# A change to a kernel

A Trainium2 kernel in raw Bass. Each change is traced through the code before it is run; then its result is given, and at the end why.

## The inputs

The reference program's inputs, by name, type and shape:

~~~text
L0_attn_hidden_states: float32 [8, 256, 256]
L0_attn_w_qkv: float32 [256, 768]
L0_attn_b_qkv: float32 [768]
L0_attn_w_proj: float32 [256, 256]
L0_attn_b_proj: float32 [256]
L0_ffn_router_w: float32 [256, 64]
L0_ffn_router_bias: float32 [64]
L0_ffn_wg: float32 [64, 256, 64]
L0_ffn_wu: float32 [64, 256, 64]
L0_ffn_wd: float32 [64, 64, 256]
L0_ffn_swg: float32 [2, 256, 256]
L0_ffn_swu: float32 [2, 256, 256]
L0_ffn_swd: float32 [2, 256, 256]
L1_attn_W_in: float32 [9248, 256]
L1_attn_conv_w: float32 [512, 1, 4]
L1_attn_conv_b: float32 [512]
L1_attn_A_log: float32 [32]
L1_attn_D_param: float32 [512]
L1_attn_dt_bias: float32 [32]
L1_attn_W_out: float32 [256, 512]
L1_ffn_W0: float32 [1024, 256]
L1_ffn_bias0: float32 [1024]
L1_ffn_W1: float32 [256, 1024]
L1_ffn_bias1: float32 [256]
~~~

## The kernel

This version passes the check below. Parts that the changes do not touch are left out, as marked.

~~~python
from contextlib import ExitStack
import concourse.bass as bass
from concourse import mybir
F32 = mybir.dt.float32
F32R = mybir.dt.float32r
BF16 = mybir.dt.bfloat16
F16 = mybir.dt.float16
ALU = mybir.AluOpType
ACT = mybir.ActivationFunctionType
AX = mybir.AxisListType
P = 128
D = 256
KD = D // P
B, S = 8, 256
NT = B * S // P
TOK = B * S
EPS = 1e-5
NH, HD = 16, 16
NE, FE, TOPK = 64, 64, 4
ROUTED = NE * FE // P
SHARED = 4
WBLK = 3 * D
BIG = 3.0e38
SH, SHD, SN = 32, 16, 128
DI = SH * SHD
NC = DI // P
CHUNK = 512
NCH = TOK // CHUNK
TPC = CHUNK // P
# ... lines 30 to 33 left out
class Chip:
    def __init__(self, nc):
        self.nc, self.count = nc, 0
        self.bank, self.held, self.kept = 0, [[], []], 0
    def next_stage(self):
        self.bank = 1 - self.bank
        for sem in self.held[self.bank]:
# ... lines 41 to 46 left out
    def sem(self, name):
        self.count += 1
        held = self.held[self.bank]
        held.append(self.nc.alloc_semaphore(f"{name}_{self.count}", num=BANKS[self.bank][len(held)]))
        return held[-1]
# ... lines 52 to 54 left out
    def memory(self, ctx):
        def sb(name, shape, dt=F32):
            self.count += 1
            return ctx.enter_context(self.nc.sbuf_tensor(f"{name}_{self.count}", shape, dt))
        def pb(name, shape):
            self.count += 1
            return ctx.enter_context(self.nc.psum_tensor(f"{name}_{self.count}", shape, F32))
        return sb, pb
# ... lines 63 to 69 left out
def repeat(eng, times, body):
    body(0)
    with eng.Fori(1, times) as i:
        body(i)
def after(eng, sem, value):
    if not isinstance(value, int) or value > 0:
        eng.wait_ge(sem, value)
def flat(ap):
    return ap.rearrange("p a b -> p (a b)")
PAIRS = ((0, 2), (1, 1), (2, 0), (0, 1), (1, 0), (0, 0))
RUNS = (((0, 3, 0), (0, 3, 0)), ((3, 5, 0), (3, 5, 1)), ((5, 6, 0), (5, 6, 2)))
PARTS = 3
ALIBI = len(PAIRS) * HD
SHIFT = ALIBI + PARTS
STACK = SHIFT + PARTS
VW = 2 * HD
FRONT = NT // NCH
FSEQS = FRONT // 2
def stage_front(chip, x, xh, xl, ident, blank, vpad, qk_dram, stack, consts, ins):
    nc = chip.nc
    chip.next_stage()
    NB = 2 * KD
    STEPS = NCH * NB
    PARTBUFS = 3
    with ExitStack() as ctx:
        sb, pb = chip.memory(ctx)
# ... lines 96 to 108 left out
        parts = sb("parts", [P, PARTBUFS, PARTS, CHUNK], BF16)
        turned = [pb(f"turned{n}", [P, KD, S]) for n in range(2)]
        pq = [pb(f"pq{n}", [P, CHUNK]) for n in range(3)]
        pv = [pb(f"pv{n}", [P, D]) for n in range(2)]
# ... lines 113 to 121 left out
        qk_mid, qk_parts = chip.sem("qk_mid"), chip.sem("qk_parts")
        qk_stored = [chip.sem("qk_stored") for _ in range(PARTBUFS)]
        v_done, v_out, gaps_set = chip.sem("v_done"), chip.sem("v_out"), chip.sem("gaps_set")
        def tiles(g):
            return slice(g * FRONT, (g + 1) * FRONT)
# ... lines 127 to 133 stand in the diff
                sp.dma_start(x[:, tiles(0), :], ins["x"][:, tiles(0), :]).then_inc(x_in[0], 16)
                sp.dma_start(ident[:], ins["ident"]).then_inc(ident_in, 16)
                sp.dma_start(wraw[:], ins["wqkv"]).then_inc(raw_loaded, 16)
                sp.dma_start(bqk[:], ins["bqk"]).then_inc(loaded, 16)
                sp.dma_start(bv[:], ins["bv"]).then_inc(loaded, 16)
                for g in range(1, NCH):
                    sp.dma_start(x[:, tiles(g), :], ins["x"][:, tiles(g), :]).then_inc(x_in[g], 16)
                sp.dma_start(stack[ALIBI:, :, :, :, :], ins["alibi"]).then_inc(consts["loaded"], 16)
                for name in ("identb", "causal_add", "reach", "bproj", "wproj"):
                    sp.dma_start(consts[name][:], ins[name]).then_inc(consts["loaded"], 16)
                for n in range(STEPS):
# ... lines 145 to 152 stand in the diff
                        for u in range(FIRST_UNITS):
                            load_stack(sp, qk_dram, stack, consts["in_loaded"], u)
                for m in range(STEPS - PARTBUFS, STEPS):
                    sp.wait_ge(qk_stored[m % PARTBUFS], stored_until(m))
            @block.gpsimd
            def _(pool):
                chip.clear_old()
                link = linker(pool, pool_link)
                def deviations(g):
                    pool.wait_ge(var_ready, g + 1)
                    link(nc.gpsimd.tensor_tensor(rstd[:, tiles(g)], var[:, tiles(g)], power[:, tiles(g)], ALU.pow))
                    nc.gpsimd.tensor_tensor(shift[:, tiles(g)], negmean[:, tiles(g)], rstd[:, tiles(g)],
                                            ALU.mult).then_inc(rstd_ready, 1)
# ... lines 166 to 242 left out
                def take(n):
                    act.wait_ge(qk_done, n + 1)
                    if n >= 2:
                        act.wait_ge(qk_rest, n - 1)
                    if n >= PARTBUFS:
                        act.wait_ge(qk_stored[n % PARTBUFS], stored_until(n - PARTBUFS))
                    blk = n % NB
                    form = dict(bias=bqk_s[:, blk:blk + 1], scale=1.0 / HD if blk < KD else 1.0)
                    nc.scalar.activation(whole[:, n % 2, :], pq[n % 3][:], ACT.Identity, **form)
                    nc.scalar.activation(parts[:, n % PARTBUFS, split_order(n)[0], :], pq[n % 3][:], ACT.Identity,
                                         **form).then_inc(qk_whole, 1)
# ... lines 254 to 264 left out
            def _(dve):
# ... lines 266 to 288 left out
                def split(n):
                    high, mid, _ = (parts[:, n % PARTBUFS, m, :] for m in split_order(n))
                    dve.wait_ge(qk_whole, n + 1)
                    if n >= 2:
                        dve.wait_ge(qk_parts, n - 1)
                    nc.vector.tensor_tensor(rest[:, n % 2, :], whole[:, n % 2, :], high, ALU.subtract
                                            ).then_inc(qk_rest, 1)
                    dve.wait_ge(qk_rest, n + 1)
                    nc.vector.tensor_copy(mid, rest[:, n % 2, :]).then_inc(qk_mid, 1)
                def keep(t):
# ... lines 299 to 304 left out
                    for odd in range(2):
                        at = odd * (VW + HD)
# ... lines 307 to 329 left out
HALF = NH // 2
UNITS = 2 * B
QUADS = 4
HEADS = [2 * g + odd for odd in range(2) for g in range(QUADS)]
ROOM = 6
# ... lines 335 to 337 left out
S_BANKS, T_BANKS = 3, 2
# ... lines 339 to 341 left out
def load_stack(sp, qk_dram, stack, in_loaded, u):
    seq, k = u // 2, u % 2
# ... lines 344 to 352 stand in the diff
    chip.next_stage()
    STEPS = UNITS * HALF
    LOADS = 2 * len(RUNS)
    with ExitStack() as ctx:
        sb, pb = chip.memory(ctx)
# ... lines 358 to 372 left out
        loaded, in_loaded = consts["loaded"], consts["in_loaded"]
# ... lines 374 to 382 left out
        with nc.Block() as block:
# ... lines 384 to 522 left out
            def _(dve):
                def maxima(n):
# ... lines 525 to 529 left out
                    src, dst = ps[n % S_BANKS], masked[:, n % 2, :]
# ... lines 531 to 547 left out
                def add(seq):
                    dve.wait_ge(projected, seq + 1)
                    nc.vector.tensor_tensor(y[:, 2 * seq:2 * seq + 2, :], misc[:].rearrange("p (t n) -> p t n", n=D),
                                            bproj[:].unsqueeze(1).broadcast_to([P, 2, D]), ALU.add
                                            ).then_inc(y_ready, 1)
                dve.wait_ge(loaded, 6 * 16)
                for i in range(-LEAD * HALF, LAST_ADD + 1):
# ... lines 555 to 560 left out
                            invert(u, half)
                        normalise(u)
# ... lines 563 to 568 stand in the diff
BLANKS = SLOT_TILES // BLANK
QUAD = 4
NQ = SLOT_TILES // QUAD
COPIES = 3 * QUAD
DEEP = 3
# ... lines 574 to 595 stand in the diff
        wraw = sb("wraw", [P, KD, NE])
        wh = sb("wh", [P, KD, NE], F32R)
# ... lines 598 to 622 left out
        before = sb("before", [P, NE])
        own = sb("own", [P, 2])
        spot = sb("spot", [P, 3, NT, TOPK], U32)
        sraw = sb("sraw", [P, SHARED, WBLK])
        sh = sb("sh", [P, SHARED, WBLK], F32R)
        sl = sb("sl", [P, SHARED, WBLK], F32R)
        none = sb("none", [P, 1])
        gate = sb("gate", [P, 2, CHUNK])
        prod = sb("prod", [P, 2, CHUNK])
        hh = sb("hh", [P, 2, CHUNK], F32R)
        hl = sb("hl", [P, 2, CHUNK], F32R)
        ps = [pb(f"ranks{n}", [P, TB, NE]) for n in range(2)]
        pn = pb("counts", [P, CHUNK])
        pg = [pb(f"pg{n}", [P, CHUNK]) for n in range(2)]
        pu = pb("pu", [P, CHUNK])
        acc = [pb(f"acc{n}", [P, 2, D]) for n in range(2)]
# ... lines 639 to 650 left out
        s_loaded, none_set = chip.sem("s_loaded"), chip.sem("none_set")
        s_half, s_split = chip.sem("s_half"), chip.sem("s_split")
        gate_done, up_done, silu_done = chip.sem("gate_done"), chip.sem("up_done"), chip.sem("silu_done")
        prod_done, hi_done, lo_done = chip.sem("prod_done"), chip.sem("hi_done"), chip.sem("lo_done")
        down_done, y_out = chip.sem("down_done"), chip.sem("y_out")
        def tiles(g):
            return slice(g * TPC, (g + 1) * TPC)
        with nc.Block() as block:
# ... lines 659 to 678 left out
                def split(s):
                    pool.wait_ge(s_loaded, 16)
                    nc.gpsimd.tensor_tensor(sh[:, s, :], sraw[:, s, :], none[:].broadcast_to([P, WBLK]),
                                            ALU.add).then_inc(s_half, 1)
                    pool.wait_ge(s_half, s + 1)
                    nc.gpsimd.tensor_tensor(sl[:, s, :], sraw[:, s, :], sh[:, s, :].bitcast(F32),
                                            ALU.subtract).then_inc(s_split, 1)
# ... lines 686 to 701 left out
            def _(pe):
# ... lines 703 to 730 left out
                def rank(g):
# ... lines 732 to 735 left out
                    for j in range(g * TPC, (g + 1) * TPC):
                        for n in range(2):
                            to = max(j + 1 - n * TB, 0)
                            if to < TB:
                                last = nc.tensor.matmul(ps[n][:, to:, :], sums[:, 1, :],
                                                        chosen[:, j:j + 1, :].broadcast_to([P, TB - to, NE]),
                                                        start=(j == 0 and n == 1), stop=(j == (n + 1) * TB - 2),
                                                        skip_group_check=True)
# ... lines 744 to 757 left out
                def hidden(bank, s, col, c, done):
                    tok = bass.ts(c, CHUNK)
                    terms = [(w, a, k) for k in range(KD) for w, a in ((sh, xh), (sh, xl), (sl, xh))]
                    for m, (w, a, k) in enumerate(terms):
                        last = nc.tensor.matmul(bank[:], w[:, s, col + k * P:col + (k + 1) * P], a[:, k, tok],
                                                start=(m == 0), stop=(m == len(terms) - 1))
                    last.then_inc(done, 1)
                def down(c, s):
                    pe.wait_ge(lo_done, c * SHARED + (s + 1))
                    if s == 0:
                        after(pe, y_out, c)
                    for i in range(TPC):
                        for m, (a, w) in enumerate(((hh, sh), (hh, sl), (hl, sh))):
                            last = nc.tensor.matmul(acc[i // 2][:, i % 2, :], a[:, s % 2, i * P:(i + 1) * P],
                                                    w[:, s, 2 * D:3 * D], start=(s == 0 and m == 0 and i % 2 == 0),
                                                    stop=(s == SHARED - 1 and m == 2), skip_group_check=True)
                    last.then_inc(down_done, 1)
                def body(c):
                    first = isinstance(c, int)
                    for s in range(SHARED):
                        pe.wait_ge(s_split, s + 1)
                        if not (first and s < 2):
                            pe.wait_ge(silu_done, c * SHARED + (s - 1))
                        hidden(pg[s % 2], s, 0, c, gate_done)
                        after(pe, prod_done, c * SHARED + s)
                        hidden(pu, s, D, c, up_done)
                        if s:
# ... lines 785 to 795 stand in the diff
                    return nc.scalar.activation(dst, src, ACT.Identity, bias=shift[:, kind, i:i + 1],
                                                scale=rstd[:, kind, i:i + 1])
                def high_part(b):
                    act.wait_ge(xn_turned, b + 1)
                    nc.scalar.activation(xh[:, :, b * S:(b + 1) * S], turned[b % len(turned)],
                                         ACT.Copy).then_inc(hi_ready, 1)
# ... lines 802 to 806 left out
                for b in range(B):
                    if b % 2 == 0:
                        act.wait_ge(rstd_ready, OF_X * NCH + b // 2 + 1)
# ... lines 810 to 814 left out
                def take(c):
                    act.wait_ge(down_done, (c + 1) * SHARED)
                    for n in range(2):
                        last = nc.scalar.activation(y[:, c * TPC + 2 * n:c * TPC + 2 * n + 2, :], acc[n][:], ACT.Copy)
                    last.then_inc(y_out, 1)
                for n in range(STEPS):
# ... lines 821 to 823 left out
                    nc.scalar.activation(gate[:, n % 2, :], pg[n % 2][:], ACT.Silu).then_inc(silu_done, 1)
# ... lines 825 to 827 left out
                    nc.scalar.activation(hh[:, n % 2, :], prod[:, n % 2, :], ACT.Copy).then_inc(hi_done, 1)
                    if n == 1:
                        act.wait_ge(shifted, 1)
# ... lines 831 to 837 stand in the diff
                def statistics(src, kind, g):
                    for i in range(g * TPC, (g + 1) * TPC):
                        last = nc.vector.bn_stats(stats[:, kind, i, :], src[:, i, :])
# ... lines 841 to 852 left out
                def add(g):
                    dve.wait_ge(y_scaled, g + 1)
                    link(nc.vector.tensor_tensor(flat(x[:, tiles(g), :]), flat(x[:, tiles(g), :]),
                                                 flat(y[:, tiles(g), :]), ALU.add))
# ... lines 857 to 964 left out
                nc.vector.tensor_tensor(logit[:], logit[:], top[:].unsqueeze(2).broadcast_to([P, NT, NE]),
                                        ALU.subtract).then_inc(shifted, 1)
# ... lines 967 to 972 left out
                for n in range(3, STEPS):
                    step(n)
                    k = n - 3
                    if k < TOPK:
                        link(nc.vector.tensor_tensor(moved[:], place[:],
                                                     last4[:, :, k:k + 1].broadcast_to([P, NT, NE]), ALU.is_equal))
                        link(nc.vector.tensor_tensor(moved[:], moved[:], expd[:], ALU.mult))
# ... lines 980 to 986 stand in the diff
    with ExitStack() as ctx:
        sb, pb = chip.memory(ctx)
        xg = sb("xg", [P, DEEP, QUAD, D])
        xT = sb("xT", [P, 2, QUAD, D])
# ... lines 991 to 997 stand in the diff
        w_loaded = [chip.sem("w_loaded") for _ in range(NE // QUAD)]
        x_loaded = [chip.sem("x_loaded") for _ in range(DEEP)]
        y_stored = [chip.sem("y_stored") for _ in range(2)]
# ... lines 1001 to 1004 left out
        y_out = [chip.sem("y_out") for _ in range(KD)]
        def quad(dram, g):
            return dram[g * QUAD * P:(g + 1) * QUAD * P, :].rearrange("(p s) d -> p s d", s=QUAD)
        with nc.Block() as block:
            @block.gpsimd
            def _(pool):
# ... lines 1011 to 1013 left out
                for n in range(OVER):
                    if n >= COPIES and n % QUAD == 0:
                        pool.wait_ge(down_done, (NE + n - COPIES) // QUAD + 1)
# ... lines 1017 to 1020 left out
            def _(sp):
                def load(g):
                    sp.dma_start(xg[:, g % DEEP, :, :], quad(xs, g)).then_inc(x_loaded[g % DEEP], 16)
                def experts(q):
                    sp.dma_start(weights[:, q * QUAD:(q + 1) * QUAD, :], ins["expert_quads"][q, :, :, :]
                                 ).then_inc(w_loaded[q], 16)
# ... lines 1027 to 1033 stand in the diff
                for i in range(NQ + 2):
                    if i + DEEP < NQ:
# ... lines 1036 to 1041 left out
                for n in range(2):
                    sp.wait_ge(y_stored[n], NQ // 2 * 16)
            @block.tensor
            def _(pe):
# ... lines 1046 to 1076 left out
                def down(g):
                    pe.wait_ge(hid_done, g + 1)
                    if g >= 2:
                        for k in range(KD):
                            pe.wait_ge(y_out[k], g - 1)
                    for s in range(QUAD):
                        for k in range(KD):
                            side = slice(k * FE, (k + 1) * FE)
                            last = nc.tensor.matmul(py[g % 2][k][:, s, :], hT[side, g % 2, s * P:(s + 1) * P],
                                                    expert(g, s)[side, D:], start=True, stop=True)
                    last.then_inc(down_done, 1)
# ... lines 1088 to 1096 left out
            def _(act):
                def copy(g):
# ... lines 1099 to 1101 left out
                    nc.scalar.activation(xT[:, g % 2, 0:2, :], pt[0][:], ACT.Copy).then_inc(copied[0], 1)
                copy(0)
                for g in range(NQ + 1):
                    if g + 1 < NQ:
                        copy(g + 1)
                    if g < NQ:
# ... lines 1108 to 1110 left out
                        nc.scalar.activation(gate[FE:P, g % 2, :], pgu[g % 2][0:FE, :], ACT.Silu).then_inc(silu_done, 1)
                    if g >= 1:
# ... lines 1113 to 1119 stand in the diff
                def copy(g):
                    dve.wait_ge(turned, 2 * g + 2)
# ... lines 1122 to 1125 left out
                for g in range(NQ + 1):
                    if g + 1 < NQ:
                        copy(g + 1)
                    if g < NQ:
# ... lines 1130 to 1132 left out
                        for k in range(KD):
                            last = nc.vector.tensor_tensor(hT[k * FE:(k + 1) * FE, g % 2, :], gate[FE:P, g % 2, :],
                                                           pgu[g % 2][FE:P, :], ALU.mult)
                        last.then_inc(hid_done, 1)
                    if g >= 1:
# ... lines 1138 to 1149 stand in the diff
def stage_mid(chip, x, y, xh, xl, ys, moe, t, ident, ins):
    nc = chip.nc
# ... lines 1152 to 1157 stand in the diff
        stats = sb("stats", [P, MID_KINDS, NT, 6])
        small = sb("small", [P, 5, TPC])
# ... lines 1160 to 1169 left out
        conv = sb("conv", [P, NC, CHUNK // S, S])
        valT = sb("valT", [P, 2, CHUNK])
        gate = sb("gate", [P, 2, CHUNK])
# ... lines 1173 to 1177 left out
        pin = [pb(f"pin{n}", [P, CHUNK]) for n in range(3)]
        pv = [pb(f"pv{n}", [P, CHUNK]) for n in range(2)]
        pt = pb("pt", [P, NT, SH])
# ... lines 1181 to 1186 stand in the diff
        var_ready, rstd_ready = chip.sem("var_ready"), chip.sem("rstd_ready")
        y_scaled, xn_ready, xn_turned = chip.sem("y_scaled"), chip.sem("xn_ready"), chip.sem("xn_turned")
# ... lines 1189 to 1194 left out
        gate_stored = [chip.sem("gate_stored") for _ in range(2)]
# ... lines 1196 to 1201 stand in the diff
            return slice(g * TPC, (g + 1) * TPC)
# ... lines 1203 to 1207 left out
            return c * CONVS + (v // 2 + 1) * 2 * (TAPS - 1) - 1 + v % 2
# ... lines 1209 to 1214 stand in the diff
                def body(c):
                    for v in range(NC):
                        sp.wait_ge(taken, taken_by(c, NC + v))
                        sp.dma_start(t["gate"][v, :, bass.ts(c, CHUNK)], gate[:, v % 2, :]
# ... lines 1219 to 1223 left out
                for c in range(NCH):
                    sp.wait_ge(var_ready, MID_KINDS * c + OF_X + 1)
# ... lines 1226 to 1269 left out
            def _(pe):
# ... lines 1271 to 1279 left out
                parts = [(w, a, k) for k in range(KD) for w, a in ((wh, xh), (wh, xl), (wl, xh))]
# ... lines 1281 to 1293 left out
                def values(c, some):
                    for v in some:
# ... lines 1296 to 1300 left out
                        for n in range(TPC):
                            last = nc.tensor.transpose(pv[v % 2][:, n * P:(n + 1) * P],
                                                       valT[:, v % 2, n * P:(n + 1) * P], ident[:])
                        last.then_inc(val_turned, 1)
                def body(c):
                    project(c, range(CB_IN))
# ... lines 1307 to 1312 stand in the diff
                    body(c)
# ... lines 1314 to 1337 left out
            def _(act):
# ... lines 1339 to 1341 left out
                def scale_y(g):
                    act.wait_ge(rstd_ready, MID_KINDS * g + OF_Y + 1)
                    for i in range(g * TPC, (g + 1) * TPC):
                        last = scaled(y[:, i, :], y[:, i, :], OF_Y, i)
                    last.then_inc(y_scaled, 1)
# ... lines 1347 to 1356 left out
                def take(c, some):
                    for n in some:
                        blk = order(c)[n]
                        act.wait_ge(proj_done, c * CB_IN + n + 1)
                        src = pin[n % 3]
# ... lines 1362 to 1379 left out
                def silu(c, v):
# ... lines 1381 to 1385 left out
                    nc.scalar.activation(valT[:, v % 2, :], conv[:, v, :, :].rearrange("p b s -> p (b s)"),
                                         ACT.Silu).then_inc(silu_done, 1)
                def values(c, v):
# ... lines 1389 to 1397 stand in the diff
                    take(c, range(BETWEEN))
                    scale_y(c + 1)
                    take(c, range(BETWEEN, CB_IN))
# ... lines 1401 to 1416 left out
                nc.scalar.activation(flat(soft[:]), flat(soft[:]), ACT.Ln, bias=1.0).then_inc(soft_done, 1)
# ... lines 1418 to 1426 left out
                    values(LAST, v)
# ... lines 1428 to 1445 stand in the diff
                    link(last)
# ... lines 1447 to 1457 left out
                def add(g):
                    dve.wait_ge(y_scaled, g + 1)
                    link(nc.vector.tensor_tensor(flat(x[:, tiles(g), :]), flat(x[:, tiles(g), :]),
                                                 flat(y[:, tiles(g), :]), ALU.add))
                def low_parts(g):
                    for b in range(2 * g, 2 * g + 2):
                        dve.wait_ge(hi_ready, b + 1)
                        nc.vector.tensor_tensor(xl[:, :, b * S:(b + 1) * S], turned[b % 2][:],
                                                xh[:, :, b * S:(b + 1) * S].bitcast(F32),
                                                ALU.subtract).then_inc(lo_ready, 1)
                def convolve(c, first):
                    n = c * CONVS + first * (TAPS - 1)
                    dve.wait_ge(taken, taken_by(c, first + 1))
                    for k in range(TAPS - 2, -1, -1):
                        for v in (first, first + 1):
                            if k < TAPS - 2:
                                dve.wait_ge(conv_link, n - 1)
                            dst = conv[:, v, :, :]
# ... lines 1476 to 1491 stand in the diff
                        combine(c + 1)
                        statistics(y, OF_Y, c + 1)
# ... lines 1494 to 1509 left out
                nc.vector.tensor_scalar(t["negcum"][:], pcum, -1.0, None, ALU.mult)
                nc.vector.tensor_copy(t["rest"][:], prest)
# ... lines 1512 to 1519 stand in the diff
            "gate": chip.nc.dram_tensor("ssm_gate", (NC, P, TOK), F32).ap(),
            "valT": chip.nc.dram_tensor("ssm_val", (NC, P, TOK), F32).ap(),
            "x": chip.nc.dram_tensor("ssm_x", (P, NT, D), F32).ap(),
# ... lines 1523 to 1531 left out
BPC = CHUNK // S
KEEP = GROUPS + 2
CUMS = 5
EARLY = SH // 2
# ... lines 1536 to 1545 left out
        sb, pb = chip.memory(ctx)
# ... lines 1547 to 1559 left out
        gate = sb("gate", [P, 2, CHUNK])
        direct = sb("direct", [P, 2, CHUNK])
        late = sb("late", [P, SH - EARLY, KD * P])
# ... lines 1563 to 1567 left out
        py = [pb(f"py{n}", [P, CHUNK]) for n in range(2)]
# ... lines 1569 to 1639 left out
                def split(b, j):
                    i = b * PER + j
                    pool.wait_ge(w_loaded[i % 2], (i // 2 + 1) * 16)
                    if b:
                        pool.wait_ge(c_done, (b - 1) * BLK_STEPS + (NCH - 1) * PER + j + 1)
                    nc.gpsimd.tensor_tensor(wh[:, j, :], wraw[:, i % 2, :], none[:].broadcast_to([P, WCOL]),
                                            ALU.add).then_inc(w_half, 1)
                    pool.wait_ge(w_half, i + 1)
                    nc.gpsimd.tensor_tensor(wl[:, j, :], wraw[:, i % 2, :], wh[:, j, :].bitcast(F32),
                                            ALU.subtract).then_inc(w_split, 1)
# ... lines 1650 to 1840 left out
                def take(m):
                    b, c = m // NCH, m % NCH
                    cols = slice(c * CHUNK, (c + 1) * CHUNK)
                    dve.wait_ge(y_done, 2 * m + 2)
                    dve.wait_ge(gate_loaded[m % 2], (m // 2 + 1) * 32)
                    nc.vector.scalar_tensor_tensor(direct[:, m % 2, :], direct[:, m % 2, :], skip[:, b:b + 1],
                                                   py[m % 2][:], ALU.mult, ALU.add).then_inc(z_half, 1)
                    dve.wait_ge(z_half, m + 1)
                    nc.vector.tensor_tensor(out[:, b, cols], direct[:, m % 2, :], gate[:, m % 2, :],
                                            ALU.mult).then_inc(z_out, 1)
# ... lines 1851 to 1886 left out
        sb, pb = chip.memory(ctx)
# ... lines 1888 to 1905 left out
        acc = [pb(f"acc{n}", [P, 2, D]) for n in range(2)]
# ... lines 1907 to 1916 left out
        down_done, y_half, y_out = chip.sem("down_done"), chip.sem("y_half"), chip.sem("y_out")
# ... lines 1918 to 1983 left out
                def down(g, n):
                    m = g * NFH + n
                    pe.wait_ge(hid_done, m + 1)
                    if n == 0 and g:
                        pe.wait_ge(y_half, g)
                    for i in range(TPC):
                        for j, w in enumerate((wh, wl)):
                            last = nc.tensor.matmul(acc[i // 2][:, i % 2, :], hid[:, m % DEEP_HID, i * P:(i + 1) * P],
                                                    w[:, n, D:2 * D], start=(n == 0 and j == 0 and i % 2 == 0),
                                                    stop=(n == NFH - 1 and j == 1), skip_group_check=True)
                    last.then_inc(down_done, 1)
# ... lines 1995 to 2008 left out
                def take(b):
                    act.wait_ge(projected, b + 1)
                    nc.scalar.activation(y[:, 2 * b:2 * b + 2, :], po[b % 2][:], ACT.Copy).then_inc(y_in, 1)
# ... lines 2012 to 2014 left out
                def scale_y(kind, g, half, done):
                    act.wait_ge(rstd_ready, until(kind, g))
                    for i in range(g * TPC + 2 * half, g * TPC + 2 * half + 2):
                        last = scaled(y[:, i, :], y[:, i, :], kind, i)
                    last.then_inc(done, 1)
# ... lines 2020 to 2088 left out
                def add(g, scaled):
                    dve.wait_ge(scaled, 2 * (g + 1))
                    return nc.vector.tensor_tensor(flat(x[:, tiles(g), :]), flat(x[:, tiles(g), :]),
                                                   flat(y[:, tiles(g), :]), ALU.add)
                def hidden(g, n):
                    m = g * NFH + n
                    dve.wait_ge(gelu_done, m + 1)
                    if m >= DEEP_HID:
                        dve.wait_ge(down_done, m - DEEP_HID + 1)
                    nc.vector.tensor_copy(hid[:, m % DEEP_HID, :], act16[:, n % 2, :]).then_inc(hid_done, 1)
# ... lines 2099 to 2131 left out
def program(nc, io):
    with ExitStack() as mem:
        chip = Chip(nc)
        x = mem.enter_context(nc.sbuf_tensor("x", [P, NT, D], F32))
        y = mem.enter_context(nc.sbuf_tensor("y", [P, NT, D], F32))
        ident = mem.enter_context(nc.sbuf_tensor("ident", [P, P], F32))
        xs = nc.dram_tensor("slots_in", (SLOT_ROWS, D), F32).ap()
        ys = nc.dram_tensor("slots_out", (SLOT_ROWS, D), F32).ap()
        xs_clear = chip.kept_sem("xs_clear")
        sb, _ = chip.memory(mem)
        moe = {
            "slots": sb("slots", [P, NT, TOPK], U32),
            "share": sb("share", [P, NT, TOPK]),
# ... lines 2145 to 2151 stand in the diff
        with ExitStack() as att:
            sb, _ = chip.memory(att)
            vpad = sb("vpad", [P, NT, NH * VW])
            stack = sb("stack", [STACK, ROOM, 2, HALF, S], BF16)
            consts = {
# ... lines 2157 to 2159 left out
                "causal_add": sb("mask", [P, P], BF16),
                "reach": sb("reach", [P, 2 * P]),
# ... lines 2162 to 2177 stand in the diff
    return [start ** (i + 1) for i in range(n)]
def layouts(a):
# ... lines 2180 to 2209 left out
    for shared in ("swg", "swu"):
        sh = a["L0_ffn_" + shared].reshape(2, KD, P, SHARED // 2, P).transpose(2, 0, 3, 1, 4)
# ... lines 2212 to 2215 left out
    down = a["L0_ffn_wd"].reshape(NE, FE, KD, P).transpose(0, 2, 1, 3)
# ... lines 2217 to 2221 left out
    first = np.arange(NE, dtype=np.float32) * P
# ... lines 2223 to 2253 left out
    io = {}
    for name, v in arrays.items():
        io[name] = nc.dram_tensor(f"in_{name}", v.shape, mybir.dt.from_np(v.dtype), kind="ExternalInput").ap()
# ... lines 2257 to 2262 left out
~~~

## The check

Each version is built for the chip and then run in the instruction-level simulator with its race detector on. The run must end, and the outputs must be finite and agree with the reference within bounds. A version can fail by a data race, a semaphore race, a deadlock, NaN or inf, wrong values, a read of memory that it has not written, or a refusal by the build. The simulator fills memory that was never written with NaN and refuses most reads of bytes that still belong to an earlier tile.

## Change 1, to the kernel above

~~~diff
--- before.py
+++ after.py
@@ -127,7 +127,7 @@
         def split_order(n):
             return (0, 1, 2) if n % NB < KD else (2, 1, 0)
         def stored_until(n):
-            return (n // PARTBUFS + 1) * 16
+            return (n // PARTBUFS + 1) * FSEQS * 16
         with nc.Block() as block:
             @block.sync
             def _(sp):
@@ -145,8 +145,10 @@
                     c, blk = n // NB, n % NB
                     sp.wait_ge(qk_parts, n + 1)
                     side, k = blk // KD, blk % KD
-                    sp.dma_start(qk_dram[side, k, :, :, c * CHUNK:(c + 1) * CHUNK].rearrange("r p t -> p r t"),
-                                 parts[:, n % PARTBUFS, :, :]).then_inc(qk_stored[n % PARTBUFS], 16)
+                    for b in range(FSEQS):
+                        sp.dma_start(qk_dram[side, k, c * FSEQS + b, :, :, :].rearrange("r p l -> p r l"),
+                                     parts[:, n % PARTBUFS, :, b * S:(b + 1) * S]
+                                     ).then_inc(qk_stored[n % PARTBUFS], 16)
                     if n == NB + 1:
                         for m in range(NB - PARTBUFS, NB):
                             sp.wait_ge(qk_stored[m % PARTBUFS], stored_until(m))
@@ -344,9 +346,9 @@
     for side in range(2):
         for run in RUNS:
             r, z, at = run[side]
-            src = qk_dram[side, k, at:at + z - r, :, seq * S:(seq + 1) * S]
-            sp.dma_start(stack[r * HD:z * HD, u % ROOM, side, :, :],
-                         src.rearrange("r (c j) l -> (r c) j l", c=HD)).then_inc(in_loaded[u % ROOM], 16)
+            src = qk_dram[side, k, seq, at:at + z - r, :, :]
+            sp.dma_start(stack[r * HD:z * HD, u % ROOM, side, :, :].rearrange("p j l -> p (j l)"),
+                         src.rearrange("r (c j) l -> (r c) (j l)", c=HD)).then_inc(in_loaded[u % ROOM], 16)
 FILL_FIRST, FILL_AT = 7, 4
 def stage_attention(chip, vpad, qk_dram, stack, consts, y, ident, fill, ins):
     nc = chip.nc
@@ -563,6 +565,9 @@
                     if i % HALF == AT_ADD and u >= 2 and u % 2 == 0:
                         add(u // 2 - 1)
 OVER = NE
+LATE = 2
+NOW = NCH - LATE
+LATE_STEPS = SHARED * LATE
 SLOT_TILES = NE + OVER
 SLOT_ROWS = SLOT_TILES * P
 BLANK = 8
@@ -574,22 +579,22 @@
 WEXP = D + P
 U32 = mybir.dt.uint32
 I32 = mybir.dt.int32
-def stage_moe(chip, x, y, ident, xs, xs_clear, fill, ys, t, ins):
+def stage_moe(chip, front, spare, x, xh, xl, y, ident, xs, xs_clear, fill, ys, t, ins):
     with ExitStack() as room:
         sb, _ = chip.memory(room)
-        xh, xl = (sb(name, [P, KD, TOK], F32R) for name in ("xh", "xl"))
         rows = sb("rows", [P, NT, D])
         stage_route(chip, x, rows, xh, xl, y, ident, xs, xs_clear, fill, t, ins)
+    front.close()
     with ExitStack() as room:
         sb, _ = chip.memory(room)
         weights = sb("weights", [P, NE, WEXP])
-        stage_slots(chip, ident, xs, ys, weights, t, ins)
+        stage_slots(chip, spare, ident, xs, ys, weights, t, ins)
 def stage_route(chip, x, rows, xh, xl, y, ident, xs, xs_clear, fill, t, ins):
     nc = chip.nc
     chip.next_stage()
     TB = 8
     WBLK = 3 * D
-    STEPS = SHARED * NCH
+    STEPS = SHARED * NOW
     slots, share, owner = t["slots"], t["share"], t["owner"]
     with ExitStack() as ctx:
         sb, pb = chip.memory(ctx)
@@ -785,11 +790,11 @@
                             down(c, s - 1)
                         elif not first:
                             down(c - 1, SHARED - 1)
-                repeat(pe, NCH, body)
+                repeat(pe, NOW, body)
                 pe.wait_ge(owner_found, 1)
                 nc.tensor.matmul(pn[0:1, 2 * P:3 * P], own[:, 0:1], ident[:], start=True, stop=True,
                                  skip_group_check=True).then_inc(owner_turned, 1)
-                down(NCH - 1, SHARED - 1)
+                down(NOW - 1, SHARED - 1)
             @block.scalar
             def _(act):
                 def scaled(dst, src, kind, i):
@@ -831,7 +836,7 @@
                         nc.scalar.activation(flat(expd[:]), flat(logit[:]), ACT.Exp).then_inc(exp_done, 1)
                     if n % SHARED == 0 and n:
                         take(n // SHARED - 1)
-                take(NCH - 1)
+                take(NOW - 1)
             @block.vector
             def _(dve):
                 link = linker(dve, chain)
@@ -980,7 +985,7 @@
                         link(nc.vector.tensor_reduce(share[:, :, k], moved[:], AX.X, ALU.add))
                 dve.wait_ge(owner_turned, 1)
                 nc.vector.tensor_copy(owner[:], pn[0:1, 2 * P:3 * P]).then_inc(owner_out, 1)
-def stage_slots(chip, ident, xs, ys, weights, t, ins):
+def stage_slots(chip, spare, ident, xs, ys, weights, t, ins):
     nc = chip.nc
     chip.next_stage()
     owner = t["owner"]
@@ -991,7 +996,7 @@
         gate = sb("gate", [P, 2, QUAD * P])
         hT = sb("hT", [P, 2, QUAD * P])
         copies = sb("copies", [P, COPIES, WEXP])
-        yg = sb("yg", [P, 2, QUAD, D])
+        yg = [spare[:, n, 0:QUAD * D].rearrange("p (s d) -> p s d", d=D) for n in range(2)]
         pt = [pb(f"pt{n}", [P, 2, D]) for n in range(2)]
         pgu = [pb(f"pgu{n}", [P, QUAD * P]) for n in range(2)]
         py = [[pb(f"py{n}{k}", [P, QUAD, P]) for k in range(KD)] for n in range(2)]
@@ -1027,7 +1032,7 @@
                 def store(g):
                     for k in range(KD):
                         sp.wait_ge(y_out[k], g + 1)
-                    sp.dma_start(quad(ys, g), yg[:, g % 2, :, :]).then_inc(y_stored[g % 2], 16)
+                    sp.dma_start(quad(ys, g), yg[g % 2]).then_inc(y_stored[g % 2], 16)
                 for g in range(DEEP):
                     load(g)
                     experts(g)
@@ -1113,7 +1118,7 @@
                         act.wait_ge(down_done, g)
                         if g >= 3:
                             act.wait_ge(y_stored[(g - 1) % 2], (g - 1) // 2 * 16)
-                        nc.scalar.activation(yg[:, (g - 1) % 2, :, 0:P], py[(g - 1) % 2][0][:],
+                        nc.scalar.activation(yg[(g - 1) % 2][:, :, 0:P], py[(g - 1) % 2][0][:],
                                              ACT.Copy).then_inc(y_out[0], 1)
             @block.vector
             def _(dve):
@@ -1138,12 +1143,13 @@
                         dve.wait_ge(down_done, g)
                         if g >= 3:
                             dve.wait_ge(y_stored[(g - 1) % 2], (g - 1) // 2 * 16)
-                        nc.vector.tensor_copy(yg[:, (g - 1) % 2, :, P:D], py[(g - 1) % 2][1][:]).then_inc(y_out[1], 1)
+                        nc.vector.tensor_copy(yg[(g - 1) % 2][:, :, P:D], py[(g - 1) % 2][1][:]).then_inc(y_out[1], 1)
 TAPS = 4
 CB_IN = 2 * NC + 1
 BLOCKS = [b for v in range(NC) for b in (v, NC + v)] + [2 * NC]
 LAST_BLOCKS = [2 * NC] + list(range(2 * NC))
 BACK = 2 * TPC
+SCALE_AT = 4
 BETWEEN = 6
 MID_KINDS = 2
 OF_Y, OF_X = range(MID_KINDS)
@@ -1152,6 +1158,7 @@
     chip.next_stage()
     slots, share = moe["slots"], moe["share"]
     val = t["val"].rearrange("p v (t n) -> p v t n", n=P)
+    sh, sl, l_gate, prod, hh, hl = (t["late"][n] for n in ("sh", "sl", "gate", "prod", "hh", "hl"))
     with ExitStack() as ctx:
         sb, pb = chip.memory(ctx)
         back = sb("back", [P, BACK, TOPK, D])
@@ -1181,6 +1188,11 @@
         pcum = pin[0][:].rearrange("p (t h) -> p t h", h=SH)
         prest = pin[1][:, 0:B * SH].rearrange("p (b h) -> p b h", h=SH)
         pcT = [flat(bank[:])[0:SH, :] for bank in (turned[0], turned[1], pt, turned[0])]
+        pg, pu = pin[0:2], pin[2]
+        acc = [bank[:].rearrange("p (a d) -> p a d", d=D) for bank in pv]
+        conv_room = conv[:].rearrange("p v b s -> p (v b s)")
+        sraw = [conv_room[:, 0:WBLK], conv_room[:, WBLK:2 * WBLK], flat(valT[:])[:, 0:WBLK],
+                flat(gate[:])[:, 0:WBLK]]
         LAST = NCH - 1
         fetched = [chip.kept_sem("fetched") for _ in range(BACK)]
         added, chain, pool_link = chip.sem("added"), chip.sem("norm_chain"), chip.sem("pool_link")
@@ -1196,6 +1208,11 @@
         act_link, soft_done, ld_done = chip.sem("act_link"), chip.sem("soft_done"), chip.sem("ld_done")
         z_turned, sums_done = chip.sem("z_turned"), chip.sem("sums_done")
         cum_out, cum_stored, x_stored = chip.sem("cum_out"), chip.sem("cum_stored"), chip.sem("x_stored")
+        s_loaded = [chip.sem("s_loaded") for _ in range(2)]
+        s_half, s_split = chip.sem("s_half"), chip.sem("s_split")
+        l_gate_done, l_up_done, l_silu_done = chip.sem("l_gate_done"), chip.sem("l_up_done"), chip.sem("l_silu_done")
+        l_prod_done, l_hi_done, l_lo_done = chip.sem("l_prod_done"), chip.sem("l_hi_done"), chip.sem("l_lo_done")
+        l_down_done, l_out = chip.sem("l_down_done"), chip.sem("l_out")
         CONSTS = 4
         CONVS = NC * (TAPS - 1)
         def tiles(g):
@@ -1209,6 +1226,8 @@
         with nc.Block() as block:
             @block.sync
             def _(sp):
+                for s in range(SHARED):
+                    sp.dma_start(sraw[s], ins["shared_w"][:, s, :]).then_inc(s_loaded[min(s, 1)], 16)
                 sp.dma_start(wraw[:], ins["w_in"]).then_inc(raw_loaded, 16)
                 for dst, src in ((tri, "tri"), (chan, "chan"), (dt_bias, "dt_bias"), (rate, "rate_log")):
                     sp.dma_start(dst[:], ins[src]).then_inc(loaded, 16)
@@ -1307,6 +1326,37 @@
                     values(c, (0, 1))
                     turn(c + 1)
                     values(c, (2, 3))
+                def hidden(bank, s, col, c, done):
+                    terms = [(w, a, k) for k in range(KD) for w, a in ((sh, xh), (sh, xl), (sl, xh))]
+                    for m, (w, a, k) in enumerate(terms):
+                        last = nc.tensor.matmul(bank[:], w[:, s, col + k * P:col + (k + 1) * P],
+                                                a[:, k, c * CHUNK:(c + 1) * CHUNK],
+                                                start=(m == 0), stop=(m == len(terms) - 1))
+                    last.then_inc(done, 1)
+                def late_down(n):
+                    s = n % SHARED
+                    pe.wait_ge(l_lo_done, n + 1)
+                    if s == 0 and n:
+                        pe.wait_ge(l_out, n // SHARED)
+                    for i in range(TPC):
+                        for m, (a, w) in enumerate(((hh, sh), (hh, sl), (hl, sh))):
+                            last = nc.tensor.matmul(acc[i // 2][:, i % 2, :], a[:, i * P:(i + 1) * P],
+                                                    w[:, s, 2 * D:3 * D], start=(s == 0 and m == 0 and i % 2 == 0),
+                                                    stop=(s == SHARED - 1 and m == 2), skip_group_check=True)
+                    last.then_inc(l_down_done, 1)
+                def late_step(n):
+                    c, s = NOW + n // SHARED, n % SHARED
+                    pe.wait_ge(s_split, min(n, SHARED - 1) + 1)
+                    if n >= 2:
+                        pe.wait_ge(l_silu_done, n - 1)
+                    hidden(pg[n % 2], s, 0, c, l_gate_done)
+                    after(pe, l_prod_done, n)
+                    hidden(pu, s, D, c, l_up_done)
+                    if n:
+                        late_down(n - 1)
+                for n in range(LATE_STEPS):
+                    late_step(n)
+                late_down(LATE_STEPS - 1)
                 pe.wait_ge(split_done, 2)
                 turn(0)
                 for c in range(NCH - 1):
@@ -1389,9 +1439,35 @@
                     act.wait_ge(val_turned, c * NC + v + 1)
                     nc.scalar.activation(val[:, v, c * TPC:(c + 1) * TPC, :],
                                          pv[v % 2][:].rearrange("p (t n) -> p t n", n=P), ACT.Copy).then_inc(val_out, 1)
+                def split(s):
+                    act.wait_ge(s_loaded[min(s, 1)], 16 if s == 0 else (SHARED - 1) * 16)
+                    nc.scalar.activation(sh[:, s, :], sraw[s], ACT.Copy).then_inc(s_half, 1)
+                def late_step(n):
+                    act.wait_ge(l_gate_done, n + 1)
+                    if n:
+                        act.wait_ge(l_prod_done, n)
+                    nc.scalar.activation(l_gate[:], pg[n % 2][:], ACT.Silu).then_inc(l_silu_done, 1)
+                    act.wait_ge(l_prod_done, n + 1)
+                    if n:
+                        act.wait_ge(l_down_done, n)
+                    nc.scalar.activation(hh[:], prod[:], ACT.Copy).then_inc(l_hi_done, 1)
+                def late_out(m):
+                    c = NOW + m
+                    act.wait_ge(l_down_done, (m + 1) * SHARED)
+                    for n in range(2):
+                        last = nc.scalar.activation(y[:, c * TPC + 2 * n:c * TPC + 2 * n + 2, :], acc[n], ACT.Copy)
+                    last.then_inc(l_out, 1)
+                for s in range(SHARED):
+                    split(s)
                 act.wait_ge(loaded, CONSTS * 16)
                 act.wait_ge(padded, 1)
-                scale_y(0)
+                for n in range(LATE_STEPS):
+                    late_step(n)
+                    if n and n % SHARED == 0:
+                        late_out(n // SHARED - 1)
+                    if n == min(SCALE_AT, LATE_STEPS - 1):
+                        scale_y(0)
+                late_out(LATE - 1)
                 normal(0)
                 high_part(0)
                 for c in range(LAST):
@@ -1428,18 +1504,34 @@
             @block.vector
             def _(dve):
                 link = linker(dve, chain)
+                def combine_two(i):
+                    for j in (i, i + 1):
+                        dve.wait_ge(fetched[j % BACK], (j // BACK + 1) * TOPK * 16)
+                    for k in range(TOPK):
+                        for j in (i, i + 1):
+                            if k:
+                                dve.wait_ge(added, i * TOPK + 2 * k + j - i - 1)
+                            nc.vector.scalar_tensor_tensor(y[:, j, :], back[:, j % BACK, k, :],
+                                                           share[:, j, k:k + 1], y[:, j, :], ALU.mult,
+                                                           ALU.add).then_inc(added, 1)
                 def combine(g):
+                    if g == NOW:
+                        dve.wait_ge(l_out, LATE)
                     for i in range(g * TPC, (g + 1) * TPC, 2):
-                        for j in (i, i + 1):
-                            dve.wait_ge(fetched[j % BACK], (j // BACK + 1) * TOPK * 16)
-                        for k in range(TOPK):
-                            for j in (i, i + 1):
-                                if k:
-                                    dve.wait_ge(added, i * TOPK + 2 * k + j - i - 1)
-                                nc.vector.scalar_tensor_tensor(y[:, j, :], back[:, j % BACK, k, :],
-                                                               share[:, j, k:k + 1], y[:, j, :], ALU.mult,
-                                                               ALU.add).then_inc(added, 1)
+                        combine_two(i)
                     dve.wait_ge(added, (g + 1) * TPC * TOPK)
+                def split(s):
+                    dve.wait_ge(s_half, s + 1)
+                    nc.vector.tensor_tensor(sl[:, s, :], sraw[s], sh[:, s, :].bitcast(F32), ALU.subtract
+                                            ).then_inc(s_split, 1)
+                def late_step(n):
+                    dve.wait_ge(l_silu_done, n + 1)
+                    dve.wait_ge(l_up_done, n + 1)
+                    nc.vector.tensor_tensor(prod[:], l_gate[:], pu[:], ALU.mult).then_inc(l_prod_done, 1)
+                    dve.wait_ge(l_hi_done, n + 1)
+                    if n:
+                        dve.wait_ge(l_down_done, n)
+                    nc.vector.tensor_tensor(hl[:], prod[:], hh[:].bitcast(F32), ALU.subtract).then_inc(l_lo_done, 1)
                 def statistics(src, kind, g):
                     for i in range(g * TPC, (g + 1) * TPC):
                         last = nc.vector.bn_stats(stats[:, kind, i, :], src[:, i, :])
@@ -1476,16 +1568,32 @@
                             nc.vector.scalar_tensor_tensor(dst, pad[:, v, :, k:k + S], chan[:, v, k:k + 1], dst,
                                                            ALU.mult, ALU.add).then_inc(conv_link, 1)
                             n += 1
+                for s in range(SHARED):
+                    split(s)
                 dve.wait_ge(raw_loaded, 16)
                 nc.vector.tensor_copy(flat(wh[:]), flat(wraw[:])).then_inc(split_done, 1)
                 dve.wait_ge(split_done, 1)
+                late_step(0)
                 nc.vector.tensor_tensor(flat(wl[:]), flat(wraw[:]), flat(wh[:]).bitcast(F32),
                                         ALU.subtract).then_inc(split_done, 1)
                 dve.wait_ge(loaded, CONSTS * 16)
-                combine(0)
+                late_step(1)
+                combine_two(0)
+                late_step(2)
+                if LATE_STEPS > SHARED:
+                    late_step(3)
+                combine_two(2)
+                dve.wait_ge(added, TPC * TOPK)
                 statistics(y, OF_Y, 0)
-                add(0)
-                statistics(x, OF_X, 0)
+                for n in range(4 if LATE_STEPS > SHARED else 3, LATE_STEPS):
+                    late_step(n)
+                    if n == 5:
+                        add(0)
+                    if n == 6:
+                        statistics(x, OF_X, 0)
+                if LATE_STEPS == SHARED:
+                    add(0)
+                    statistics(x, OF_X, 0)
                 low_parts(0)
                 for c in range(NCH):
                     if c + 1 < NCH:
@@ -1512,8 +1620,14 @@
 def stage_ssm(chip, x, xh, xl, y, ys, moe, ident, ins):
     with ExitStack() as outer:
         sb, _ = chip.memory(outer)
+        with ExitStack() as same:
+            sb_late, _ = chip.memory(same)
+            late = {"sh": sb_late("late_sh", [P, SHARED, WBLK], F32R), "sl": sb_late("late_sl", [P, SHARED, WBLK], F32R),
+                    "gate": sb_late("late_gate", [P, CHUNK]), "prod": sb_late("late_prod", [P, CHUNK]),
+                    "hh": sb_late("late_hh", [P, CHUNK], F32R), "hl": sb_late("late_hl", [P, CHUNK], F32R)}
         t = {
             "val": sb("val", [P, NC, TOK]),
+            "late": late,
             "negcum": sb("negcum", [P, NT, SH]),
             "rest": sb("rest", [P, B, SH]),
             "cum": chip.nc.dram_tensor("ssm_cum", (SH, TOK), F32).ap(),
@@ -2145,7 +2259,7 @@
             "owner": sb("owner", [1, P], I32),
         }
         front = mem.enter_context(ExitStack())
-        blank = front.enter_context(nc.sbuf_tensor("blank", [P, BLANK, D], F32))
+        blank = front.enter_context(nc.sbuf_tensor("blank", [P, BLANK, D], F32, side="right"))
         def fill(sp, part):
             rows = xs.rearrange("(a p n) d -> a p (n d)", p=P, n=BLANK)
             sp.dma_start(rows[part, :, :], flat(blank[:])).then_inc(xs_clear, 16)
@@ -2162,16 +2276,18 @@
                 "in_loaded": [chip.kept_sem("in_loaded") for _ in range(ROOM)],
                 "loaded": chip.kept_sem("att_loaded"),
             }
-            qk_dram = nc.dram_tensor("qk_parts", (2, KD, PARTS, P, TOK), BF16).ap()
+            qk_dram = nc.dram_tensor("qk_parts", (2, KD, B, PARTS, P, S), BF16).ap()
             with ExitStack() as first:
                 sb, _ = chip.memory(first)
                 xh, xl = (sb(name, [P, KD, TOK], F32R) for name in ("xh", "xl"))
                 stage_front(chip, x, xh, xl, ident, blank, vpad, qk_dram, stack, consts, io)
             stage_attention(chip, vpad, qk_dram, stack, consts, y, ident, fill, io)
-        stage_moe(chip, x, y, ident, xs, xs_clear, (range(FILL_FIRST, BLANKS), fill), ys, moe, io)
-        front.close()
+        with ExitStack() as same:
+            sb, _ = chip.memory(same)
+            spare = sb("spare", [P, KD, TOK])
         sb, _ = chip.memory(mem)
         xh, xl = (sb(name, [P, KD, TOK], F32R) for name in ("xh", "xl"))
+        stage_moe(chip, front, spare, x, xh, xl, y, ident, xs, xs_clear, (range(FILL_FIRST, BLANKS), fill), ys, moe, io)
         stage_ssm(chip, x, xh, xl, y, ys, moe, ident, io)
 def slopes(n):
     start = 2.0 ** (-8.0 / n)
~~~

### Trace

1. Hunks in order.
 - `stored_until` gains a factor FSEQS.
 - The qk store becomes FSEQS DMAs into a per-sequence DRAM layout, and `load_stack` reads that layout.
 - New constants are LATE, NOW, LATE_STEPS and SCALE_AT; `stage_moe` takes `front`, `spare`, xh and xl.
 - The route stage runs the shared experts for only NOW chunks.
 - `yg` in the slots stage becomes views of `spare`.
 - `stage_mid` gains aliases (pg, pu, acc, sraw, late buffers), 12 semaphores, four SP loads, and late steps on PE, ACT and DVE; `combine` is split.
 - `late` is allocated and freed before `val`.
 - `blank` moves to side "right", and `spare` is freed before xh and xl are made.

2. The constants: NT=16, NCH=4, FRONT=4, FSEQS=2, NB=4, STEPS=16 (front), NOW=2, LATE_STEPS=8.

3. qk stores. Can a wait be met by the wrong increments? Slot 1 takes n=1 (two DMAs, 32) and n=4 (64). At n=5 SP waits for m=1 at 32 while the stores of n=4 are in flight. ACT's `take(4)` already waited `stored_until(1)`=32 before refilling the slot, and SP stored n=4 only after `qk_parts` 5, so 32 was complete. m=3 uses slot 0 with 64; n=6 has not been issued. The last trips, n=13..15, wait for (n//3+1)*32 with nothing behind them. Closed.

4. qk shapes. The store source is `[128,3,256]` and its destination `[3,128,256]` viewed p r l. In the load, r steps 128*256 and c steps 8*256, so (r c) merges with 16 c's per r. The destination is 16*(z-r) partitions by 2048 elements. Each load still adds one 16 to `in_loaded`. Values match the old layout.

5. Route with two chunks of the shared experts. `repeat(pe, NOW, body)` runs c=0 and c=1. ACT takes chunk 0 at n=4 and `take(1)` at the end. DVE's `range(3, 8)` gives k=0..4, so all four TOPK columns are made. `owner_turned` precedes PE's last `down`; DVE's step 7 needs PE only as far as `hidden`, `down(1,2)` and earlier, all issued before `owner_found` is waited for. Nothing printed still expects 16 steps. Lines 821 to 823 are left out.

6. Do `yg` writes destroy xh that the late steps need? `spare` is 16384 bytes per partition and xh takes the same address after it is freed. `spare[:, n, 0:1024]` covers columns 0..1023 of k=n, that is chunks 0 and 1. Late steps read c=2,3, columns 1024..2047. Chunks 0 and 1 were last read in the route stage, a block earlier. The end wait for `y_stored` covers the store DMAs before `stage_mid` rewrites xh.

7. Space in the slots stage, now holding xh and xl. x 16384, y 16384, ident 512, slots 256, share 256, owner 512, xh 16384, xl 16384: 67072. weights 64*384*4 = 98304: 165376. xg 12288: 177664. xT 8192: 185856. gate 4096: 189952. hT 4096: 194048. copies 12*384*4 = 18432: 212480. The Trainium skill's SBUF page gives about 208 KiB usable, 212992. The sum leaves 512 bytes; `blank` has been closed by `front.close()`. It fits unless small builder constants exceed 512 bytes, which is not shown.

8. The late buffers: sh 12288, sl 12288, gate, prod, hh, hl 2048 each: 32768. `val` is 4*2048*4 = 32768, so it covers them exactly. `val` is first written by ACT `values`, after `late_out(1)`, which waits for `l_down_done` 8; the last PE reads of sh, sl, hh, hl precede that, and DVE's last reads precede `l_lo_done` 8.

9. sraw lies in conv (2048 elements; 1536 used), valT (1024; 768) and gate (1024; 768). Readers are ACT `split` and DVE `split`. `s_loaded[1]` is awaited at 48, the total of its three DMAs, so no partial count is trusted. The later writers follow projections, which PE issues after waiting `s_split` 4. Closed. The key `shared_w` sits in lines left out.

10. Late steps, n=0. PE waits `s_split` 1, fills pin[0], then pin[2]. ACT does Silu; DVE waits silu 1 and up 1, writes prod; ACT copies hh; DVE waits `l_hi_done` 1, writes hl. n=1: PE fills pg[1], waits `l_prod_done` 1 before pu, then `late_down(0)` after lo 1. ACT rewrites gate after prod 1 and hh after down 1; DVE rewrites hl after down 1. prod is rewritten only after hi 1. At n=2, pg[0] needs silu 1. Every single buffer has its reader awaited.

11. Does step 4 deadlock? PE runs `hidden(4)`, `late_down(3)`. DVE is at `late_step(4)`, having done both `combine_two` calls and `statistics(y, OF_Y, 0)`. ACT finishes hh, then `late_out(0)` on `l_down_done` 4, then `scale_y(0)` on `rstd_ready` 1, for which DVE's statistics are already issued. PE's `late_down(4)` waits `l_out` 1. DVE's `add(0)` after step 5 waits `y_scaled` 1, issued by ACT before its step 5. Last: `late_down(7)` on lo 8, `late_out(1)` on down 8. No cycle.

12. PSUM groups in acc. On s=0, i=0 starts and clears the bank; i=1 has no start, finds its columns clear and overwrites. The Trainium skill's PSUM page gives this as a working idiom. The second chunk's start waits `l_out` 1. Later use of pin follows `late_down(7)`, whose lo 8 implies that silu and prod have read pg and pu; pv is rewritten only after ACT's later `silu`.

13. Combine counts: `combine_two(0)` ends at added 8, `combine_two(2)` at 16 = TPC*TOPK. The waits inside keep i*TOPK+2k+j-i-1. `combine(2)` waits `l_out` 2, so y of chunks 2 and 3 is written first; chunks 0 and 1 come from the route stage. xh chunk 0 is rewritten by `high_part(0)` after `late_out(1)`.

14. Twelve more semaphores draw on `BANKS`, in lines left out; no fault can be shown there.

15. Weighing: the riskiest new access is `yg` over xh, closed by the range `0:QUAD*D` against chunks 2 and 3. The remaining doubts are the 512 spare bytes and the semaphore bank. No printed line gives a failure, so the forecast is a pass.

Verdict before the run: it passes the check (chance of passing: 77 in 100).

### Result

The version deadlocked.

~~~text
DeadlockException: Deadlock detected!
simulate(): machine quiescent with 31 timeline(s) still parked — deadlock:
  core 0 I-4517: parked on SemWait { wait: SyncWait { sync_type: semaphore, id: 183, ant_name: Some("y_out_184"), wait_mode: sem_ge_imm, wait_value: Some(1), wait_reg: None }, receive_overhead_ns: 29 }
  core 0 I-4689: parked on SemWait { wait: SyncWait { sync_type: semaphore, id: 182, ant_name: Some("down_done_183"), wait_mode: sem_ge_imm, wait_value: Some(4), wait_reg: None }, receive_overhead_ns: 8 }
  core 0 I-5110: parked on SemWait { wait: SyncWait { sync_type: semaphore, id: 178, ant_name: Some("silu_done_179"), wait_m
~~~

## Trying a fix

The `y_out_184` line waits for 1 and the `down_done_183` line for 4; the `silu_done_179` line is cut. With the names' order they fit the route stage: PE's `down(1, 0)` and ACT's `take(0)`. The change makes `repeat(pe, NOW, body)` run `Fori(1, 2)`, one trip. The wait for 1 is immediate, with `wait_reg: None`, so the loop value is likely the plain integer 1. Then `first = isinstance(c, int)` is true for c=1 too, and `elif not first: down(c - 1, SHARED - 1)` is skipped. Chunk 0 issues only s=0, 1, 2: `down_done` stays at 3, `take(0)` never raises `y_out`, and PE parks. The skipped `silu_done` guards for s<2 are the same slip. A repair must identify chunk 0 by value; the definition of `first` serves both uses.

~~~diff
--- before.py
+++ after.py
@@ -779,5 +779,5 @@
                     last.then_inc(down_done, 1)
                 def body(c):
-                    first = isinstance(c, int)
+                    first = isinstance(c, int) and c == 0
                     for s in range(SHARED):
                         pe.wait_ge(s_split, s + 1)
~~~

For c=1 and s=0 PE now waits for `silu_done` 3 and issues `down(0, 3)`, which takes `down_done` to 4. `take(0)` then raises `y_out` to 1 before `down(1, 0)` needs it, and the final count is 8. A register value still gives false. No semaphore or byte is added. The remaining risk is a second fault in the slots stage or the late steps, which the stopped run likely never reached. Chance of passing: 77 in 100.

The patched version failed with a data race.

~~~text
RaceCondition: Single-core race (core 0)
WRITE(late_prod_233) without proper synchronization with prior op READ(late_prod_233) which is DVE instruction #1077, but this WRITE is only synchronized with DVE instructions through #1076.
Prior Instruction I-9453 : DVE TensorTensor wait:S[l_hi_done_309]>=1 out=[dt.float32r@late_hl_235_set:[[512, 128], [1, 512]]] in=[dt.float32@late_prod_233_set:[[512, 128], [1, 512]], dt.float32@late_hh_234_set:[[512, 128], [1, 512]]] op=AluOpType.subtract  update:S[l_lo_done_310]++1
Current Instruction I-9458 : DVE TensorTensor wait:S[l_up_done_306]>=2 out=[dt.float32@late_prod_233_set:[[512, 128], [1, 512]]] in=[dt.float32@late_gate_232_set:[[512, 128], [1, 512]], dt.float32@pin2_265_set:[[512, 128], [1, 512]]] op=AluOpType.mult  update:S[l_prod_done_308]++1
~~~

### A second try, on top of the first

The first cause held: the deadlock is gone, and a race in `stage_mid` that it hid now shows. The prior instruction, I-9453, reads `late_prod_233` to write `late_hl_235` and raises `l_lo_done`; it is `late_step(0)` on DVE. The current one, I-9458, waits for `l_up_done` 2 and overwrites prod in `late_step(1)`. PE raises `l_up_done` 2 before `late_down(0)`, the place where it waits for `l_lo_done` 1. Neither that wait nor `l_silu_done` 2 covers the subtraction, DVE instruction #1077, and queue order on DVE does not count as a wait. Trace step 10 awaited only ACT's read of prod. DVE must await `l_lo_done` n before it rewrites prod. For gate, hh and hl, the waits for `l_prod_done` n and `l_down_done` n already cover the earlier accesses.

~~~diff
--- before.py
+++ after.py
@@ -1528,4 +1528,6 @@
                     dve.wait_ge(l_silu_done, n + 1)
                     dve.wait_ge(l_up_done, n + 1)
+                    if n:
+                        dve.wait_ge(l_lo_done, n)
                     nc.vector.tensor_tensor(prod[:], l_gate[:], pu[:], ALU.mult).then_inc(l_prod_done, 1)
                     dve.wait_ge(l_hi_done, n + 1)
~~~

Step n on DVE now waits until its own subtraction of step n-1 has finished reading prod. That subtraction is issued earlier in the same queue and depends on nothing behind the new wait, so no cycle arises; counts and space stay as they are. PE's waits on `l_lo_done` are unchanged. A further race around the reused conv, valT, pin and pv areas, or in left-out lines, remains possible, but the printed chains cover those. Chance of passing: 80 in 100.

The patched version passed the check.

The pass confirms both hunks together. That the loop value is an int, a guess in the first try, is borne out: `and c == 0` changes nothing otherwise. The patched version was not run on a chip. It cures both faults and keeps the whole change. It gives up only any overlap of DVE's subtraction with the next write of `prod`. For the second fault the pass shows only that the checker is satisfied: neither run shows that a chip would overwrite `prod` before the subtraction has read it.

## Why change 1 failed

`isinstance(c, int)` tests the index's type, while `body` needs to know whether this is chunk 0. The two agree only while the loop passes a non-int. The rule comes from the code. These lines were protected before by the trip count: `repeat(pe, NCH, body)` looped over 1 to 3 and evidently got a non-int index. A chip running the failing program would hang too: the increment is missing from PE's stream.

The second fault has its own rule: for a later write on DVE, the checker counts an earlier DVE instruction's read as finished only when a wait or an explicit drain covers it. Single-buffered `prod` has two readers, ACT's copy to `hh` and DVE's own subtraction, and its next write needs both. The route stage allocates `prod` with two halves, so a half comes up for rewriting only two steps later.

The trace in hindsight. Step 5 rightly says that `repeat(pe, NOW, body)` runs c=0 and c=1, but it did not run `body(1)` through its `first` branch with an int index. It went wrong at "ACT takes chunk 0 at n=4 and `take(1)` at the end": `take(0)` waits for `down_done` 4, which never comes. Its claim that `down(1,2)` and everything earlier is issued before `owner_found` is waited for was therefore false: `down(0, 3)` is never issued and PE parks in `down(1, 0)`. Step 11 searched only the mid stage for a cycle. Step 15 is false where it says that no printed line gives a failure: the printed `late_step` lines of PE, ACT and DVE give the second one.

Step 10 is also false where it says that every single buffer has its reader awaited. That `prod` "is rewritten only after hi 1" is true, but it covers only ACT's read, not DVE's own. The deadlock came first; once it was mended, the second run reported that pair, and the patched version passed with the added wait.

To carry over. When a change shortens a hardware loop to a single trip, trace every test on the index's type, such as `isinstance(c, int)`, with the index taken as a constant, and recount the increments that the skipped branch would have made. For each buffer that is rewritten, list all readers of the old contents, those on the writing engine included, and find the wait that covers each.
